# A change to a kernel

A Trainium2 kernel in Tile. Each change is traced through the code before it is run; then its result is given, and at the end why.

## The inputs

From the reference program:

~~~python
kernel_name = 'mk_gnn_preln_d1_gnn_r8_e49cb8'
_drawn_inputs = setup_inputs
def setup_inputs(seed: int=0):
    np.random.seed(seed)
    _w = jnp.asarray
    def _rec_inputs():
        import jax
        import jax.numpy as jnp
        _gk = jax.random.key(seed)
        x = -0.0003713 + 1 * jax.random.normal(jax.random.fold_in(_gk, 1), (6250, 256), jnp.float32)
        src = jax.random.randint(jax.random.fold_in(_gk, 2), (100000,), 0, 6250, jnp.int32)
        dst = jax.random.randint(jax.random.fold_in(_gk, 3), (100000,), 0, 6250, jnp.int32)
        _o = jnp.argsort(dst, stable=True)
        src = src[_o]
        dst = dst[_o]
        return (x, src, dst)
    x, src, dst = _rec_inputs()
    def _L0_gnn_setup():
        import jax, jax.numpy as jnp
        import numpy as np
        N = 6250
        E = 100000
        C = 256
        NOUT = 64
        NL = 4
        def _glorot(key, shape):
            fan_in, fan_out = (shape[-2], shape[-1])
            lim = np.sqrt(6.0 / (fan_in + fan_out)).astype(np.float32)
            return jax.random.uniform(key, shape, jnp.float32, -lim, lim)
        key = jax.random.key(seed)
        ks = jax.random.split(key, 16)
        inp = {'x': jax.random.normal(ks[0], (N, C), jnp.float32), 'src': jax.random.randint(ks[1], (E,), 0, N, jnp.int32), 'dst': jax.random.randint(ks[2], (E,), 0, N, jnp.int32), 'W1s': _glorot(ks[3], (NL - 1, C, C)), 'b1s': jax.random.normal(ks[4], (NL - 1, C), jnp.float32) * 0.01, 'W2s': _glorot(ks[5], (NL - 1, C, C)), 'b2s': jax.random.normal(ks[6], (NL - 1, C), jnp.float32) * 0.01, 'W3s': _glorot(ks[7], (NL - 1, C, C)), 'b3s': jax.random.normal(ks[8], (NL - 1, C), jnp.float32) * 0.01, 'cW1': _glorot(ks[9], (C, C)), 'cb1': jax.random.normal(ks[10], (C,), jnp.float32) * 0.01, 'cW2': _glorot(ks[11], (C, NOUT)), 'cb2': jax.random.normal(ks[12], (NOUT,), jnp.float32) * 0.01, 'cW3': _glorot(ks[13], (NOUT, C)), 'cb3': jax.random.normal(ks[14], (C,), jnp.float32) * 0.01}
        return inp
    _L0_gnn_all = _L0_gnn_setup()
    _L0_gnn_in = {k: v for k, v in _L0_gnn_all.items() if k in ('W1s', 'b1s', 'W2s', 'b2s', 'W3s', 'b3s', 'cW1', 'cb1', 'cW2', 'cb2', 'cW3', 'cb3')}
    del _L0_gnn_all
    return {'x': x, 'src': src, 'dst': dst, 'L0_gnn_W1s': _L0_gnn_in['W1s'], 'L0_gnn_b1s': _L0_gnn_in['b1s'], 'L0_gnn_W2s': _L0_gnn_in['W2s'], 'L0_gnn_b2s': _L0_gnn_in['b2s'], 'L0_gnn_W3s': _L0_gnn_in['W3s'], 'L0_gnn_b3s': _L0_gnn_in['b3s'], 'L0_gnn_cW1': _L0_gnn_in['cW1'], 'L0_gnn_cb1': _L0_gnn_in['cb1'], 'L0_gnn_cW2': _L0_gnn_in['cW2'], 'L0_gnn_cb2': _L0_gnn_in['cb2'], 'L0_gnn_cW3': _L0_gnn_in['cW3'], 'L0_gnn_cb3': _L0_gnn_in['cb3']}
def setup_inputs(seed=0):
    import zlib
    import numpy as np
    out = dict(_drawn_inputs(seed))
    spreads = {}
    factors = {'x': 36.531,
     'L0_gnn_b1s': 64.0,
     'L0_gnn_b2s': 39.015,
     'L0_gnn_b3s': 29.823,
     'L0_gnn_cb1': 200.0,
     'L0_gnn_cb2': 200.0,
     'L0_gnn_cb3': 200.0}
    for name, (base, spread) in spreads.items():
        noise = np.random.default_rng([zlib.crc32(name.encode()), seed]).standard_normal(out[name].shape)
        drawn = base * np.exp(spread * noise) if base else spread * noise
        out[name] = jnp.asarray(drawn.astype(out[name].dtype))
    for name, factor in factors.items():
        out[name] = (out[name] * factor).astype(out[name].dtype)
    return out
~~~

## The kernel

This version passes the check below. Parts that the changes do not touch are left out, as marked.

~~~python
from contextlib import ExitStack
import concourse.bass as bass
import concourse.tile as tile
from concourse import mybir
from concourse.masks import make_identity
from concourse._compat import with_exitstack
F32 = mybir.dt.float32
I32 = mybir.dt.int32
U8 = mybir.dt.uint8
F32R = mybir.dt.float32r
BF16 = mybir.dt.bfloat16
AF = mybir.ActivationFunctionType
OP = mybir.AluOpType
PSUM = bass.MemoryType.PSUM
DRAM = bass.MemoryType.DRAM
P = 128
# ... lines 17 to 36 left out
):
# ... lines 38 to 40 left out
    NLAYER = W1s.shape[0]
    NOUT = cW2.shape[1]
    EPS = 1e-5
    KC = C // P
    NT = -(-N // P)
    LAST = N - (NT - 1) * P
    EC = -(-E // P)
    NB = NT + 1
# ... lines 49 to 51 left out
    AHEAD = 8
    GN = 4
    groups = [(t, min(GN, NT - t)) for t in range(0, NT, GN)]
    const = ctx.enter_context(tc.tile_pool(name="const", bufs=1))
# ... lines 56 to 69 left out
    slots = dram.tile([P * NSLOT, 1], I32, name="slots")
# ... lines 71 to 83 left out
    def load_x(pool, t0, n):
        xt = pool.tile([P, GN, C], F32, name="xt", bufs=3)
# ... lines 86 to 90 left out
    def norm_relu(pool):
        for t0, n in groups:
            xt = load_x(pool, t0, n)
# ... lines 94 to 107 left out
    with tc.tile_pool(name="prep", bufs=1) as prep, tc.tile_pool(
        name="norm", bufs=2
    ) as norm, tc.tile_pool(
        name="prep_ps", bufs=2, space=PSUM
    ) as pps, tc.tile_pool(name="prep_ps1", bufs=1, space=PSUM) as pps1:
# ... lines 113 to 133 left out
        hi = prep.tile([P, EC], F32, name="hi")
# ... lines 135 to 146 left out
        before = prep.tile([P, P], F32, name="before")
        nc.vector.tensor_scalar(before, before_i, 0.0, None, op0=OP.is_gt)
# ... lines 149 to 161 left out
        tiles = prep.tile([P, NB], F32, name="tiles")
        nc.vector.tensor_copy(tiles, tiles_i)
        ends = prep.tile([P, NB], F32, name="ends")
# ... lines 165 to 169 left out
        nc.tensor.matmul(prior, before, cnt, start=True, stop=True)
# ... lines 171 to 180 left out
        first = prep.tile([P, 1], F32, name="first")
# ... lines 182 to 197 left out
        slot = prep.tile([P, EC], I32, name="slot")
# ... lines 199 to 201 left out
        nc.vector.tensor_scalar(slot, slot, 7, None, op0=OP.arith_shift_right)
        addr = prep.tile([P, EC], I32, name="addr")
        nc.vector.scalar_tensor_tensor(addr, lane, float(NSLOT), slot, op0=OP.mult, op1=OP.add)
# ... lines 205 to 216 left out
        held = prep.tile([P, NSLOT], I32, name="held")
# ... lines 218 to 224 left out
        nc.vector.tensor_scalar(idx, held, 7, None, op0=OP.arith_shift_right)
# ... lines 226 to 246 left out
    layers = []
# ... lines 248 to 257 left out
    work = ctx.enter_context(tc.tile_pool(name="work", bufs=2))
    gath = ctx.enter_context(tc.tile_pool(name="gath", bufs=24))
    hots = ctx.enter_context(tc.tile_pool(name="hots", bufs=AHEAD + 4))
    ps_e = ctx.enter_context(tc.tile_pool(name="ps_e", bufs=3, space=PSUM))
    ps_m = ctx.enter_context(tc.tile_pool(name="ps_m", bufs=5, space=PSUM))
    def aggregate(table):
        rows, hot, at = {}, {}, {}
        def ready(j):
# ... lines 266 to 272 left out
        with tc.manual_schedule(engines={mybir.EngineType.DVE}):
            for j in range(AHEAD):
                ready(j)
            for j in range(NTILE):
                if j % GR == 0:
                    _, at = nc.values_load_multi_w_load_instructions(
# ... lines 279 to 298 left out
    def mlp(weights, mid, table):
        w1, b1, w2, b2, w3, b3 = weights
        for t0, n in groups:
            width = n * P
            ht = work.tile([P, KC, GN * P], F32, name="ht")
            for c in range(KC):
                ps = ps_m.tile([P, GN * P], F32, name="ps")
                for i in range(n):
                    nc.tensor.transpose(ps[:, i * P:(i + 1) * P],
                                        acc3[:, t0 + i, c * P:(c + 1) * P], ident)
                nc.vector.tensor_copy(ht[:, c, :width], ps[:, :width])
            h1 = dense(ht, KC, w1, b1, C, width, "h1")
            h2 = dense(h1, KC, w2, b2, mid, width, "h2")
            if table is None:
                xt = load_x(work, t0, n)
                nc.gpsimd.tensor_tensor(xt[:, :n, :], xt[:, :n, :],
                                        b3[:, None, :].to_broadcast([P, n, C]), OP.add)
                o = work.tile([P, GN, C], F32, name="o")
            for i in range(0, n, 2):
                m = min(2, n - i)
                ps = ps_m.tile([P, 2, C], F32, name="ps")
                for q in range(m):
                    cols = slice((i + q) * P, (i + q + 1) * P)
                    if table is None:
                        nc.tensor.matmul(ps[:, q, :], h2[:mid, 0, cols], w3, start=True, stop=True)
                    else:
                        for c in range(KC):
                            nc.tensor.matmul(ps[:, q, :], h2[:, c, cols], w3[:, c, :],
                                             start=(c == 0), stop=(c == KC - 1))
                if table is None:
                    nc.vector.tensor_tensor(o[:, i:i + m, :], ps[:, :m, :], xt[:, i:i + m, :], OP.add)
                else:
                    nc.vector.tensor_tensor(acc3[:, t0 + i:t0 + i + m, :], ps[:, :m, :],
                                            b3[:, None, :].to_broadcast([P, m, C]), OP.add)
            if table is None:
                rows_io(out, t0, n, o, False)
            else:
                rows_io(table, t0, n, acc3[:, t0:t0 + n, :], False)
    for l in range(NLAYER):
        aggregate(tables[l])
        mlp(layers[l], C, tables[l + 1])
    aggregate(tables[NLAYER])
    mlp(head, NOUT, None)
@with_exitstack
def sorted_edges(
    ctx: ExitStack,
# ... lines 345 to 362 left out
):
# ... lines 364 to 366 left out
    NLAYER = W1s.shape[0]
    NOUT = cW2.shape[1]
    EPS = 1e-5
    KC = C // P
    NT = -(-N // P)
    LAST = N - (NT - 1) * P
    GD = 4
    NSUB = 2 * NT
    GSUB = 64 // GD
    HW = NT * GD
    W = 512
    AHEAD = 3
    BATCH = 4
    Q = P // 4
    TS = 9
    T = 2 * TS
    CUT = (3, 5)
    ROUNDS = [(3, 3), (4, 4), (0, 5), (1, 6), (2, 7), (None, 8)]
    EB = -(-E // P)
    NEAR = 11 * P
# ... lines 387 to 397 stand in the diff
    const = ctx.enter_context(tc.tile_pool(name="const", bufs=1))
    dram = ctx.enter_context(tc.tile_pool(name="dram", bufs=1, space=DRAM))
    ps_g = ctx.enter_context(tc.tile_pool(name="ps_g", bufs=1, space=PSUM))
    ps_m = ctx.enter_context(tc.tile_pool(name="ps_m", bufs=2, space=PSUM))
    XY = const.tile([P, NT, 2 * C], F32R, name="XY")
    ident = const.tile([P, P], F32, name="ident")
    ident_r = const.tile([P, P], F32R, name="ident_r")
    cT = const.tile([P, GSUB, NSUB - S0], BF16, name="cT")
    loT = const.tile([P, GSUB, NSUB - S0], BF16, name="loT")
    idx = const.tile([P, left[NQ]], I32, name="idx")
    rel = const.tile([P, left[NQ]], F32, name="rel")
# ... lines 409 to 412 left out
    tables = [dram.tile([N, C], F32, name=f"table{l}") for l in range(NLAYER + 1)]
    w31d = [dram.tile([P, (KC + 1) * C], F32, name=f"w31_{l}") for l in range(NLAYER)]
    mats = [dram.tile([P, NT * n * P], U8, name=f"mat{p}") for p, (_, n) in enumerate(panels)]
    def rows_io(ap, t0, n, sb, load):
        whole = n if t0 + n < NT or LAST == P else n - 1
        if whole:
            d = ap[t0 * P:(t0 + whole) * P, :].rearrange("(t p) c -> p t c", p=P)
            s = sb[:, :whole, :]
            nc.sync.dma_start(out=s if load else d, in_=d if load else s)
        if whole < n:
            for r0, r1 in ((0, LAST // 16 * 16), (LAST // 16 * 16, LAST)):
                d = ap[(t0 + whole) * P + r0:(t0 + whole) * P + r1, :]
# ... lines 425 to 431 left out
    def load_biases(pool):
        R = 3 * NLAYER + 2
# ... lines 434 to 441 left out
        bias = const.tile([P, KC, R], F32, name="bias")
        def turn():
# ... lines 444 to 447 left out
            nc.scalar.copy(bias, ps[:, :KC * R].rearrange("p (k r) -> p k r", k=KC))
        n = NLAYER + 1
        return turn, ([bias[:, :, l] for l in range(n)],
                      [bias[:, :, n + l] for l in range(NLAYER)] + [bias[:, :, R - 1]],
                      [bias[:, :, n + NLAYER + l] for l in range(NLAYER)])
    def fused(pool, w3_aps, w1_aps):
        loaded = []
        def load(l):
            if l < NLAYER:
                loaded.append((load_w("w3", w3_aps[l], pool, nc.scalar, bufs=2),
# ... lines 458 to 461 left out
        for l in range(NLAYER):
# ... lines 463 to 484 left out
    def look(pool):
        firsts_i = pool.tile([1, EB], I32, name="near_i", bufs=1)
        with nc.allow_non_contiguous_dma(reason="each tile's first destination"):
# ... lines 488 to 490 left out
        run = pool.tile([P, EC + 1], I32, name="run", bufs=1)
# ... lines 492 to 502 left out
        edge = pool.tile([P, GSUB + 1], F32, name="edge", bufs=1)
        nc.gpsimd.iota(edge, pattern=[[-GD, GSUB + 1]], base=0, channel_multiplier=0,
                       allow_small_or_imprecise_dtypes=True)
        nc.gpsimd.tensor_scalar(edge, edge, 0.5, None, op0=OP.add)
        firsts = pool.tile([1, EB], F32, name="near", bufs=1)
# ... lines 508 to 510 left out
        for h in range(2):
# ... lines 512 to 515 left out
            nc.vector.tensor_scalar(junk[:NSUB, e0:e1], ps[:NSUB, :e1 - e0], low[:NSUB, 0:1], None,
                                    op0=OP.is_lt, op1=OP.add, accum_out=half[:NSUB, h:h + 1])
        at = pool.tile([P, 1], F32, name="at_f", bufs=1)
        nc.vector.tensor_tensor(at[:NSUB], half[:NSUB, 0:1], half[:NSUB, 1:2], OP.add)
        nc.vector.tensor_scalar(at[:NSUB], at[:NSUB], -1.0, float(P), op0=OP.add, op1=OP.mult)
        nc.vector.tensor_scalar(at[:NSUB], at[:NSUB], 0.0, float(E - NEAR), op0=OP.max, op1=OP.min)
        at_i = pool.tile([P, 1], I32, name="at_i", bufs=1)
        nc.vector.tensor_copy(at_i[:NSUB], at[:NSUB])
        near_i = pool.tile([P, NEAR], I32, name="near_i", bufs=1)
        nc.gpsimd.indirect_dma_start(
            out=near_i[:NSUB, :], out_offset=None, in_=dst.rearrange("(o e) -> o e", o=1),
# ... lines 527 to 533 stand in the diff
        nc.gpsimd.iota(place, pattern=[[0, 1]], base=0, channel_multiplier=P,
                       allow_small_or_imprecise_dtypes=True)
        node = pool.tile([P, GSUB], F32, name="node", bufs=1)
        nc.gpsimd.iota(node, pattern=[[GD, GSUB]], base=0, channel_multiplier=64,
                       allow_small_or_imprecise_dtypes=True)
        yield
        near = pool.tile([P, NEAR], F32, name="near", bufs=1)
        nc.vector.tensor_scalar(near[:NSUB], near_i[:NSUB], low[:NSUB, 0:1], None, op0=OP.subtract)
        less = pool.tile([P, GSUB + 1], F32, name="less", bufs=1)
        junk2 = pool.tile([P, NEAR], BF16, name="junk2", bufs=1)
        DV = 11
        for q in range(GSUB + 1):
            if q < DV:
                nc.vector.tensor_scalar(junk[:NSUB], near[:NSUB], float(GD * q), None,
                                        op0=OP.is_lt, op1=OP.add, accum_out=less[:NSUB, q:q + 1])
            else:
                nc.scalar.activation(junk2[:NSUB], near[:NSUB], AF.Sign, bias=edge[:NSUB, q:q + 1],
                                     accum_out=less[:NSUB, q:q + 1])
                yield
        nc.vector.tensor_scalar(less[:NSUB, DV:], less[:NSUB, DV:], -0.5, float(NEAR // 2),
                                op0=OP.mult, op1=OP.add)
        first = pool.tile([P, GSUB + 1], F32, name="first", bufs=1)
        nc.vector.tensor_scalar(first[:NSUB], less[:NSUB], at[:NSUB, 0:1], None, op0=OP.add)
        starts = pool.tile([NSUB, GSUB], I32, name="starts", bufs=1)
        nc.vector.tensor_scalar(starts, first[:NSUB, :GSUB], float(E - P), None, op0=OP.min)
        wd = pool.tile([P, GSUB, P], I32, name="wd", bufs=1)
        ws = pool.tile([P, GSUB, P], I32, name="ws", bufs=1)
        for q in range(GSUB):
            for w, e in ((wd, dst), (ws, src)):
# ... lines 563 to 567 left out
        sel = pool.tile([P, NQ, PW], F32, name="near_i", bufs=1)
        some = pool.tile([P, NQ, PW], F32, name="rel", bufs=1)
        nc.vector.tensor_copy(both[:NSUB, 0:1], first[:NSUB, 0:1])
        nc.vector.tensor_copy(both[:NSUB, 1:2], low[:NSUB])
        nc.vector.tensor_scalar(some[:NSUB], place_i[:NSUB], float(TS - 1), None, op0=OP.is_le)
        nc.vector.scalar_tensor_tensor(sel[:NSUB], place_i[:NSUB], 0.0, some[:NSUB],
                                       op0=OP.is_ge, op1=OP.mult)
        ps = ps_m.tile([P, W], F32, name="ps")
        for q in range(NQ):
            nc.tensor.matmul(ps[:PW, 2 * q:2 * q + 2], sel[:NSUB, q, :], both[:NSUB, :],
                             start=True, stop=True)
        spread = pool.tile([P, NQ, 2], F32, name="spread", bufs=1)
        nc.vector.tensor_copy(spread[:PW], ps[:PW, :2 * NQ].rearrange("p (q t) -> p q t", t=2))
        part = pool.tile([P, NQ], F32, name="part", bufs=1)
        nc.vector.scalar_tensor_tensor(part[:PW], spread[:PW, :, 1], float(-T), spread[:PW, :, 0],
                                       op0=OP.mult, op1=OP.add)
        for q, (b, _) in enumerate(gone):
            nc.vector.tensor_scalar(part[:PW, q:q + 1], part[:PW, q:q + 1], place[:PW, 0:1],
                                    float(T * P * b), op0=OP.add, op1=OP.add)
        skip = pool.tile([P, NQ], F32, name="skip", bufs=1)
        nc.vector.tensor_scalar(skip[:PW], part[:PW], float(E - P), None, op0=OP.min)
        from_i = pool.tile([P, NQ], I32, name="from_i", bufs=1)
        nc.vector.tensor_copy(from_i[:PW], skip[:PW])
        nc.vector.tensor_tensor(skip[:PW], part[:PW], skip[:PW], OP.subtract)
        base = pool.tile([P, NQ], F32, name="base", bufs=1)
        nc.vector.tensor_scalar(base[:PW], spread[:PW, :, 1], -1.0, None, op0=OP.add)
        gds = pool.tile([P, 2, NQ, P], I32, name="near_i", bufs=1)
        gd, gs = gds[:, 0], gds[:, 1]
        for q, (_, n) in enumerate(gone):
# ... lines 597 to 602 left out
        H = GSUB // 4
        for q0 in range(0, GSUB, H):
            cut = slice(q0, q0 + H)
            r = pool.tile([P, H, P], F32, name="rel", bufs=1)
            f = pool.tile([P, H, P], F32, name="f", bufs=1)
            hi = pool.tile([P, H, P], I32, name="hi", bufs=1)
            nc.vector.tensor_tensor(r[:NSUB], wd[:NSUB, cut, :],
                                    node[:NSUB, cut, None].to_broadcast([NSUB, H, P]), OP.subtract)
            nc.vector.tensor_scalar(hi[:NSUB], ws[:NSUB, cut, :], 5, ~3, op0=OP.arith_shift_right,
                                    op1=OP.bitwise_and)
            nc.vector.scalar_tensor_tensor(f[:NSUB], r[:NSUB], 1.0, hi[:NSUB],
                                           op0=OP.add, op1=OP.add)
# ... lines 615 to 618 left out
            hi = pool.tile([P, H, P], I32, name="hi", bufs=1)
            nc.vector.tensor_scalar(hi[:NSUB], ws[:NSUB, cut, :], P - 1, None, op0=OP.bitwise_and)
            nc.scalar.copy(f[:NSUB], hi[:NSUB])
            for t, o in ((r, cT), (f, loT)):
                for i in range(0, H, 4):
                    ps = ps_m.tile([P, W], F32, name="ps")
                    for k in range(4):
                        nc.tensor.transpose(ps[:, k * NSUB:(k + 1) * NSUB], t[:NSUB, i + k, :],
                                            ident[:NSUB, :NSUB])
# ... lines 628 to 635 stand in the diff
            nc.vector.scalar_tensor_tensor(fd[:n * T, q, :], colf[:n * T], skip[:n * T, q:q + 1],
                                           fd[:n * T, q, :], op0=OP.is_ge, op1=OP.mult)
            nc.scalar.copy(fs[:n * T, q, :], gs[:n * T, q, :])
        for t, o in ((fd, rel), (fs, idx)):
            ps = ps_m.tile([P, W], F32, name="ps")
            for q, (_, n) in enumerate(gone):
                nc.tensor.transpose(ps[:, left[q]:left[q + 1]], t[:n * T, q, :],
                                    ident[:n * T, :n * T])
            if o is rel:
                nc.vector.tensor_scalar(o, ps[:, :left[NQ]], -1.0, None, op0=OP.add)
            else:
                nc.vector.tensor_copy(o, ps[:, :left[NQ]])
# ... lines 648 to 650 left out
        down = pool.tile([P, EC], F32, name="near", bufs=1)
        nc.vector.tensor_tensor(down, run[:, 1:EC + 1], run[:, :EC], OP.is_lt)
        nc.vector.tensor_reduce(wrong[:, 0:1], down, axis=mybir.AxisListType.X, op=OP.max)
        size = pool.tile([P, GSUB], F32, name="size", bufs=1)
        nc.vector.tensor_tensor(size[:NSUB], less[:NSUB, 1:], less[:NSUB, :GSUB], OP.subtract)
# ... lines 656 to 658 left out
        nc.vector.tensor_scalar(wrong[:NSUB, 2:3], less[:NSUB, GSUB:], float(NEAR), None,
                                op0=OP.is_ge)
        nc.vector.scalar_tensor_tensor(wrong[:NSUB, 2:3], first[:NSUB, GSUB:], float(E),
                                       wrong[:NSUB, 2:3], op0=OP.is_lt, op1=OP.mult)
        nc.vector.tensor_scalar(size[:NSUB, 0:1], less[:NSUB, GSUB:], less[:NSUB, 0:1],
# ... lines 664 to 673 left out
        nc.vector.tensor_reduce(total, bad[:1, :4], axis=mybir.AxisListType.X, op=OP.add)
        nc.vector.tensor_scalar(good, total, 0.0, None, op0=OP.is_equal)
        yield
    def normed(pool, ps_t, ps_z):
        G = 6
# ... lines 679 to 684 left out
        def load(t0):
            n = min(G, NT - t0)
            xs[t0] = pool.tile([P, G, C], F32, name="xs", bufs=4)
            if t0 + n == NT and LAST < P:
                nc.gpsimd.memset(xs[t0][:, n - 1, :], 0.0)
            rows_io(x, t0, n, xs[t0], True)
        def moments(s):
# ... lines 692 to 696 left out
            if (i0 + n) % G == 0 or i0 + n == NT:
                t0 = (i0 + n - 1) // G * G
                std = pool.tile([P, G], F32, name="std", bufs=2)
                m = i0 + n - t0
                nc.scalar.activation(std[:, :m], mv[:, t0:t0 + m, 1], AF.Sqrt, bias=eps)
                nc.vector.reciprocal(rstd[:, t0:t0 + m], std[:, :m])
                nc.vector.scalar_tensor_tensor(shift[:, t0:t0 + m], mv[:, t0:t0 + m, 0], -1.0,
                                               rstd[:, t0:t0 + m], op0=OP.mult, op1=OP.mult)
        def scale(s):
            i0, n = pairs[s]
            h[s] = pool.tile([P, 2, C], F32, name="h", bufs=2)
            for i in range(i0, i0 + n):
                nc.scalar.activation(h[s][:, i - i0, :], xs[i // G * G][:, i % G, :], AF.Relu,
                                     bias=shift[:, i:i + 1], scale=rstd[:, i:i + 1])
        def turn(s):
            n = pairs[s][1]
            hs = h.pop(s)
            pt = ps_t.tile([P, W], F32, name="agg")
# ... lines 715 to 743 left out
        for t0 in range(0, 4 * G, G):
# ... lines 745 to 757 left out
    with tc.manual_schedule():
        with tc.tile_pool(name="prep", bufs=2) as prep, tc.tile_pool(
            name="ps_t", bufs=2, space=PSUM
        ) as ps_t, tc.tile_pool(name="ps_z", bufs=2, space=PSUM) as ps_z:
# ... lines 762 to 788 left out
        work = ctx.enter_context(tc.tile_pool(name="work", bufs=1))
        mat = {}
        weights = {}
        def load_weights(l):
            w2 = load_w("w2", W2s[l] if l < NLAYER else cW2, work, nc.sync)
            if l < NLAYER:
# ... lines 795 to 804 left out
        batches = [(p, s, q0) for p, (b0, n) in enumerate(panels)
                   for s in range(2 * b0, 2 * (b0 + n)) for q0 in range(0, GSUB, BATCH)]
        hot = {}
        def low_hot(hots, k):
            if k < len(batches):
                p, s, q0 = batches[k]
                lo = hots.tile([P, BATCH, P], BF16, name="lo", bufs=2)
# ... lines 812 to 816 left out
        def high_hot(hots, k):
            if k < len(batches):
                p, s, q0 = batches[k]
                hi = hots.tile([P, BATCH, HW], BF16, name="hi", bufs=2)
                nc.vector.tensor_tensor(
                    hi, cols[:, None, :].to_broadcast([P, BATCH, HW]),
                    cT[:, q0:q0 + BATCH, s - S0:s - S0 + 1].to_broadcast([P, BATCH, HW]),
                    OP.is_equal)
                hot[k].append(hi)
        def build(p, hots, ats, ps_b):
            b0, n = panels[p]
            at = ats.tile([P, NT, W], U8, name="at", bufs=2)
            mat[0, p] = [at[:, j, :] for j in range(NT)]
            step = 0
            for k, (pk, s, q0) in enumerate(batches):
                if pk != p:
                    continue
                lo, hi = hot.pop(k)
                for q in range(0, BATCH, 2):
                    if q == 0:
                        low_hot(hots, k + 1)
                    elif q == 2:
                        high_hot(hots, k + 1)
                    bp = ps_b.tile([P, W], F32, name="bp")
                    for i in range(2):
                        nc.tensor.matmul(bp[:, i * HW:(i + 1) * HW], lo[:, q + i, :],
                                         hi[:, q + i, :], start=True, stop=True)
                    d = (s - 2 * b0) * 64 + (q0 + q) * GD
                    o = at[:, :, d:d + 2 * GD].rearrange("p h (i d) -> p h i d", i=2)
                    v = bp[:, :2 * HW].rearrange("p (i h d) -> p h i d", i=2, d=GD)
                    step += 1
                    if step % 4:
                        nc.scalar.copy(o, v)
                    else:
                        nc.vector.tensor_copy(o, v)
                    yield
            for i in range(n):
                own = at[:, b0 + i, i * P:(i + 1) * P]
                nc.vector.tensor_tensor(own, own, ident, OP.add)
            nc.sync.dma_start(out=mats[p].rearrange("p (h d) -> p h d", h=NT), in_=at[:, :, :n * P])
            yield
        CH = 7
        def fetch(l, p, c):
            w = panels[p][1] * P
            at = chunks.tile([P, CH * W], U8, name="at", bufs=5)
            nc.sync.dma_start(out=at[:, :CH * w], in_=mats[p][:, c * CH * w:(c + 1) * CH * w])
            mat.setdefault((l, p), []).extend(at[:, j * w:(j + 1) * w] for j in range(CH))
        due, now, free = [], [0], [0]
        def later(n, fn):
            due.append((now[0] + n, fn))
        def tick():
            now[0] += 1
            run = [f for t, f in due if t <= now[0]]
# ... lines 870 to 876 stand in the diff
            later(1, lambda: nc.vector.tensor_tensor(XY[:, j:j + m, C:], z[:, :m, :],
# ... lines 878 to 895 stand in the diff
                    h2.append(work.tile([P, KC, W], F32, name="h2"))
                ps = ps_m.tile([P, W], F32, name="ps")
                for c in range(KC):
                    nc.tensor.matmul(ps[:mp, :w], weights[l][0][:, c, i * P:i * P + mp],
                                     h1[:, c, :w], start=(c == 0), stop=(c == KC - 1))
                later(2, lambda: nc.scalar.activation(h2[0][:mp, i, :w], ps[:mp, :w], AF.Relu,
                                                      bias=b2[l][:mp, i:i + 1]))
            def third(i):
                m = min(2, n - i)
                w3 = weights[l][1]
# ... lines 906 to 912 stand in the diff
                ps = ps_m.tile([P, W], F32, name="ps")
                for q in range(m):
                    nodes = slice((i + q) * P, (i + q + 1) * P)
                    o = ps[:, q * C:(q + 1) * C]
                    if end:
                        nc.tensor.matmul(o, h2[0][:mp, 0, nodes], w3[0], start=True, stop=True)
                    else:
                        for c in range(KC):
                            nc.tensor.matmul(o, h2[0][:, c, nodes], w3[:, c, :],
                                             start=(c == 0), stop=(c == KC - 1))
                v = ps[:, :m * C].rearrange("p (q c) -> p q c", c=C)
                if end:
                    z = late.tile([P, 2, C], F32, name="z", bufs=2)
                    later(2, lambda: nc.vector.tensor_tensor(z[:, :m, :], v, xt[:, :m, :], OP.add))
                    later(4, lambda: rows_io(out, b0 + i, m, z, False))
                    return
                z = work.tile([P, 2, C], F32, name="zz", bufs=3)
                later(2, lambda: nc.vector.tensor_tensor(
                    z[:, :m, :], v, w3[:, KC:, :].to_broadcast([P, m, C]), OP.add))
                def store():
                    rows_io(tables[l + 1], b0 + i, m, z, False)
                    blocks = range(b0 + i, b0 + i + m)
                    kept.update((l, j) for j in blocks)
                    if all((l, j) in used for j in blocks):
                        split(b0 + i, m, z)
                    else:
                        for j in blocks:
                            reload(l, j)
# ... lines 941 to 969 stand in the diff
                            o = self.blocks[g][3] + h * TS + k
                            nc.gpsimd.indirect_dma_start(
                                out=t, out_offset=None, in_=tables[self.l][:, :],
                                in_offset=bass.IndirectOffsetOnAxis(ap=idx[:, o:o + 1], axis=0),
                            )
                    self.sent += 1
            def advance(self):
# ... lines 977 to 985 stand in the diff
                g, rounds = self.visits[v]
                o = self.blocks[g][3]
                self.hots = {}
                for r in rounds:
                    hot = work.tile([P, 2, 2, Q], F32, name="hot", bufs=6)
                    for i, k in enumerate(ROUNDS[r]):
                        if k is not None:
                            self.hots[r, i] = hot[:, i, :, :]
                            nc.vector.tensor_tensor(
                                hot[:, i, :, :],
                                colf[:, None, i * Q:(i + 1) * Q].to_broadcast([P, 2, Q]),
                                rel[:, o + k:o + k + TS + 1:TS, None].to_broadcast([P, 2, Q]),
                                OP.is_equal)
            def add(self):
                v = self.done
                g, rounds = self.visits[v]
                b, n, i, _ = self.blocks[g]
                if rounds[0] == 0:
# ... lines 1004 to 1008 left out
                    used.add((self.l, b + i, 0))
                    if (self.l, b + i, 1) in used:
                        used.add((self.l, b + i))
# ... lines 1012 to 1014 left out
                end = rounds[-1] == len(ROUNDS) - 1
                for r in rounds:
                    for h in range(2):
                        for m, k in enumerate(ROUNDS[r]):
                            if k is not None:
                                nc.tensor.matmul(
                                    self.sums[(2 * h + m) * Q:(2 * h + m + 1) * Q, :C],
                                    self.hots[r, m][:, h, :], self.rows[g, h, k], start=False,
                                    stop=(r == (len(ROUNDS) - 2 if m == 0 else len(ROUNDS) - 1)))
                self.done += 1
                if self.done < self.n:
                    self.one_hots(self.done)
                if end:
                    self.finish(b, n, i, self.sums)
            def finish(self, b, n, g, sums):
                u = work.tile([P, C], F32, name="u", bufs=1)
                later(1, lambda: nc.scalar.copy(u, sums[:, :C]))
                if g == 0:
                    self.h1 = work.tile([P, KC, W], F32, name="h1", bufs=2)
                h1 = self.h1
                def turn():
                    if g % 2 == 0:
                        self.pt = ps_g.tile([P, KC, 2 * P], F32, name="pt")
                    i = g % 2
# ... lines 1039 to 1060 stand in the diff
                if l and chunks is None:
                    return
                if l and j % CH == 0:
                    while len(mat.get((l, p), ())) < min(NT, j + 3 * CH):
                        fetch(l, p, len(mat.get((l, p), ())) // CH)
                    if j >= NT - 2 * CH and ready[0] + NT < len(units):
                        ln, pn, _ = units[ready[0] + NT]
                        fetch(ln, pn, len(mat.get((ln, pn), ())) // CH)
                if (l, p) not in mat:
                    return
                w = panels[p][1] * P
# ... lines 1072 to 1077 left out
                ring[ready[0]] = a
                ready[0] += 1
        def product(l, p, ps_a, beside):
            b0, n = panels[p]
            w = n * P
            agg = [ps_a.tile([P, W], F32, name="agg") for _ in range(KC)]
            built = 0
            for j in range(NT):
                u = now[0]
                tick()
                layers[l].advance()
                prepare(u + 1 + AHEAD)
                if beside is not None:
                    goal = (GSUB * panels[p + 1][1] + 1) * (j + 1) // (NT - AHEAD)
                    while built < goal:
                        next(beside, None)
                        built += 1
                a = ring.pop(u)
                for c in range(KC):
                    for half in range(2):
                        o = half * C + c * P
# ... lines 1099 to 1113 stand in the diff
            name="ats", bufs=1
        ) as ats, tc.tile_pool(name="rings", bufs=AHEAD + 1) as rings, tc.tile_pool(name="gath", bufs=8) as gath, tc.tile_pool(
            name="ps_a", bufs=2, space=PSUM
        ) as ps_a, tc.tile_pool(name="ps_b", bufs=2, space=PSUM) as ps_b:
            layers[0].begin(0)
# ... lines 1119 to 1139 stand in the diff
            layers[NLAYER].advance()
@with_exitstack
def kernel_body(
    ctx: ExitStack,
    tc: tile.TileContext,
    x: bass.AP,
    src: bass.AP,
    dst: bass.AP,
    W1s: bass.AP,
# ... lines 1149 to 1160 left out
):
    nc = tc.nc
    keep = ctx.enter_context(tc.tile_pool(name="keep", bufs=1))
    good = keep.tile([1, 1], I32, name="good")
    rest = (x, src, dst, W1s, b1s, W2s, b2s, W3s, b3s, cW1, cb1, cW2, cb2, cW3, cb3, out)
    sorted_edges(tc, good, *rest)
    done = nc.values_load(good[0:1, 0:1], min_val=0, max_val=1)
    with tc.If(done == 0):
# ... lines 1169 to 1173 left out
def kernel(**inputs):
# ... lines 1175 to 1179 left out
    for name in _INS:
        a = _np.ascontiguousarray(inputs[name])
        arrays[f"in_{name}_dram"] = a
        args.append(nc.dram_tensor(f"in_{name}_dram", a.shape, mybir.dt.from_np(a.dtype), kind="ExternalInput").ap())
    shape, dtype = _OUT
    args.append(nc.dram_tensor("out_0_dram", shape, mybir.dt.from_np(_np.dtype(dtype)), kind="ExternalOutput").ap())
# ... lines 1186 to 1189 left out
~~~

## The check

Each version is built for the chip and then run in the instruction-level simulator with its race detector on. The run must end, and the outputs must be finite and agree with the reference within bounds. A version can fail by a data race, a semaphore race, a deadlock, NaN or inf, wrong values, a read of memory that it has not written, or a refusal by the build. The simulator fills memory that was never written with NaN and refuses most reads of bytes that still belong to an earlier tile. Tile gives a tile its slot at its first write; tiles of one tag take their slots in the order in which the code first writes them, while other ready work may be reordered; a deadlock over slots is found when the kernel is built. The race detector takes semaphore waits and drains, with what follows from them, as order. Queue order serves between TensorE's matmuls and transposes, except in the row-tile case below; on another engine it does not order a compute instruction's write after an earlier compute instruction's read, whatever the distance. It also counts as data races, when nothing orders them, two engines on one PSUM bank and 32-partition quadrant, reads included; two matmuls from different row tiles of one tiling mode into one bank and quadrant; and two Pool instructions in which different Q7 cores both read or both write the same 16 partitions, the cores being counted from each operand's start partition. A wait on an engine's compute instruction covers its earlier compute instructions. Most reads of SBUF or PSUM bytes last written under another tensor's name are refused, padding included.

## Change 1, to the kernel above

~~~diff
--- before.py
+++ after.py
@@ -387,11 +387,11 @@
     EC = 892
     FULL = 112
     assert NSUB < P and FULL * EC < E <= FULL * EC + EC + 1
-    gone = [(0, 4), (4, 4), (8, 4), (12, 4), (41, 4)]
-    panels = [(16, 3), (19, 3), (22, 3), (25, 4), (29, 4), (33, 4), (37, 4), (45, 4)]
+    gone = [(0, 4), (4, 4), (8, 4), (12, 4), (16, 3), (44, 4), (48, 1)]
+    panels = [(19, 3), (22, 4), (26, 4), (30, 4), (34, 3), (37, 3), (40, 4), (44, 4)]
     S0 = 2 * panels[0][0]
-    assert sorted([b + i for b, n in gone for i in range(n)]
-                  + [b + i for b, n in panels for i in range(n)]) == list(range(NT))
+    assert gone[-2] == panels[-1] and sorted(
+        b + i for b, n in gone[:-2] + gone[-1:] + panels for i in range(n)) == list(range(NT))
     NQ = len(gone)
     PW = 4 * T
     left = [T * sum(n for _, n in gone[:q]) for q in range(NQ + 1)]
@@ -527,7 +527,7 @@
             in_offset=bass.IndirectOffsetOnAxis(ap=at_i[:NSUB, 0:1], axis=1),
         )
         yield
-        place_i = pool.tile([P, NQ, PW], I32, name="place_i", bufs=1)
+        place_i = pool.tile([P, NQ, PW], I32, name="hi", bufs=1)
         for q, (b, _) in enumerate(gone):
             nc.gpsimd.iota(place_i[:, q, :], pattern=[[1, PW]], base=T * b, channel_multiplier=-TS)
         place = pool.tile([P, 1], F32, name="place", bufs=1)
@@ -628,8 +628,8 @@
                     nc.scalar.copy(o[:, q0 + i:q0 + i + 4, :],
                                    ps[:, :4 * NSUB].rearrange("p (q s) -> p q s", q=4)[:, :, S0:])
             yield
-        fd = pool.tile([P, NQ, P], F32, name="rel", bufs=1)
-        fs = pool.tile([P, NQ, P], F32, name="f", bufs=1)
+        fd = pool.tile([P, NQ, P], F32, name="wd", bufs=1)
+        fs = pool.tile([P, NQ, P], F32, name="near", bufs=1)
         for q, (_, n) in enumerate(gone):
             nc.vector.tensor_scalar(fd[:n * T, q, :], gd[:n * T, q, :], base[:n * T, q:q + 1], None,
                                     op0=OP.subtract)
@@ -870,7 +870,7 @@
             due[:] = [(t, f) for t, f in due if t > now[0]]
             for f in run:
                 f()
-        used, kept = set(), set()
+        used, kept, wanted, lent = set(), set(), [], [0]
         BACK = 3
         def split(j, m, z):
             nc.scalar.copy(XY[:, j:j + m, :C], z[:, :m, :])
@@ -878,18 +878,30 @@
                                                      XY[:, j:j + m, :C].bitcast(F32), OP.subtract))
         def reload(l, j):
             if (l, j) in used and (l, j) in kept and l < NLAYER:
+                wanted.append((l, j))
+                bring()
+        def bring():
+            while wanted and lent[0] < BACK:
+                l, j = wanted.pop(0)
+                lent[0] += 1
                 z = work.tile([P, 1, C], F32, name="back", bufs=BACK)
                 if j == NT - 1 and LAST < P:
-                    nc.gpsimd.memset(z, 0.0)
+                    nc.vector.memset(z, 0.0)
                 rows_io(tables[l + 1], j, 1, z, True)
-                later(5, lambda: split(j, 1, z))
-        def mlp(l, b0, n, h1):
+                def back(j=j, z=z):
+                    split(j, 1, z)
+                    later(1, given)
+                later(5, back)
+        def given():
+            lent[0] -= 1
+            bring()
+        def mlp(l, b0, n, h1, hurry):
             w = n * P
             end = l == NLAYER
             mid = NOUT if end else C
             mp = min(mid, P)
-            start = max(now[0] + 2, free[0])
-            free[0] = start + 8
+            start = max(now[0] + 2 - hurry, free[0])
+            free[0] = start + (5 + (n + 1) // 2 if hurry else 8)
             h2 = []
             def second(i):
                 if i == 0:
@@ -906,7 +918,7 @@
                 if end:
                     xt = late.tile([P, 2, C], F32, name="xt", bufs=3)
                     if b0 + i + m == NT and LAST < P:
-                        nc.gpsimd.memset(xt[:, m - 1, :], 0.0)
+                        nc.vector.memset(xt[:, m - 1, :], 0.0)
                     rows_io(x, b0 + i, m, xt, True)
                     nc.vector.tensor_tensor(xt[:, :m, :], xt[:, :m, :],
                                             w3[1][:, None, :].to_broadcast([P, m, C]), OP.add)
@@ -941,29 +953,38 @@
                     if sum(1 for k, _ in kept if k == l) == NT:
                         layers[l + 1].begin(now[0])
                         later(1, lambda: load_weights(l + 1))
-                later(3, store)
+                later(3 - hurry, store)
             def at(t, fn):
                 due.append((t, fn))
             for i in range(-(-mid // P)):
                 at(start + i, lambda i=i: second(i))
             for i in range(0, n, 2):
-                at(start + 5 + i // 2, lambda i=i: third(i))
+                at(start + 5 - hurry + i // 2, lambda i=i: third(i))
         class Gathered:
             def __init__(self, l):
                 self.l, self.sent, self.done = l, 0, 0
                 self.first = None
-                self.last = (l + 1) * len(panels) * NT - TAIL
+                self.end = ends[l] - TAIL
                 self.blocks = [(b, n, i, left[q] + i * T)
-                               for q, (b, n) in enumerate(gone) for i in range(n)]
+                               for q, (b, n) in enumerate(gone) for i in range(n)
+                               if l == 0 or (b, n) != panels[-1]]
+                self.alone = {b + i for b, n, i, _ in self.blocks}
                 self.visits = [(g, rounds) for g in range(len(self.blocks)) for rounds in VISITS[l > 0]]
                 self.n = len(self.visits)
                 self.rows = {}
+                self.upto = [0]
+                for _, rounds in self.visits:
+                    self.upto.append(self.upto[-1] + 2 * len(self.tiles(rounds)))
+            @staticmethod
+            def tiles(rounds):
+                return sorted({k for r in rounds for k in ROUNDS[r] if k is not None})
             def begin(self, t):
-                self.first = t
+                self.first = when[t] + LEAD
+                self.pace = (when[self.end] - self.first) / (self.upto[-1] - self.upto[1])
             def send(self, upto):
                 while self.sent < min(upto, self.n):
                     g, rounds = self.visits[self.sent]
-                    for k in sorted({k for r in rounds for k in ROUNDS[r] if k is not None}):
+                    for k in self.tiles(rounds):
                         for h in range(2):
                             t = gath.tile([P, C], F32, name="rows")
                             self.rows[g, h, k] = t
@@ -977,9 +998,8 @@
                 if self.first is None:
                     return
                 self.send(self.done + ahead[0])
-                t0 = self.first + LEAD
-                while self.done < self.n and now[0] >= t0 + (
-                        self.last - t0) * self.done // (self.n - 1):
+                while self.done < self.n and when[min(now[0], len(units))] >= self.first + (
+                        self.upto[self.done + 1] - self.upto[1]) * self.pace:
                     self.add()
                     self.send(self.done + ahead[0])
             def one_hots(self, v):
@@ -1039,22 +1059,28 @@
                     for c in range(KC):
                         nc.tensor.transpose(self.pt[:, c, i * P:(i + 1) * P],
                                             u[:, c * P:(c + 1) * P], ident)
-                    if i == 1:
+                    if i == 1 or g == n - 1:
                         for c in range(KC):
-                            nc.scalar.activation(h1[:, c, g // 2 * 2 * P:][:, :2 * P],
-                                                 self.pt[:, c, :], AF.Relu,
+                            nc.scalar.activation(h1[:, c, (g - i) * P:(g + 1) * P],
+                                                 self.pt[:, c, :(i + 1) * P], AF.Relu,
                                                  bias=b1[self.l][:, c:c + 1])
                     if g == n - 1:
-                        mlp(self.l, b, n, h1)
-                later(3, turn)
-        units = [(l, p, j) for l in range(NLAYER + 1) for p in range(len(panels))
-                 for j in range(NT)]
-        alone = [b + i for b, n in gone for i in range(n)]
+                        mlp(self.l, b, n, h1, b == gone[-1][0])
+                later(2 if b == gone[-1][0] else 3, turn)
+        PRE = GSUB * panels[0][1] // 2
+        last = [len(panels) - 1 - (l == 0) for l in range(NLAYER + 1)]
+        units = [(0, -1, j) for j in range(PRE)] + [
+            (l, p, j) for l in range(NLAYER + 1) for p in range(last[l] + 1) for j in range(NT)]
         ahead = [2]
-        LEAD, TAIL = 12, 10
+        LEAD, TAIL = 75, 8
+        ends = [PRE + NT * sum(k + 1 for k in last[:l + 1]) for l in range(NLAYER + 1)]
+        when = [0.0]
+        for l, p, _ in units:
+            beside = panels[p + 1][1] / 3 if l == 0 and p >= 0 else 0
+            when.append(when[-1] + (panels[p][1] + 2 + beside if p >= 0 else 7))
         VISITS = [[[0, 1], [2], [3], [4], [5]], [[0, 1, 2], [3, 4, 5]]]
         layers = [Gathered(l) for l in range(NLAYER + 1)]
-        ready, ring = [0], {}
+        ready, ring = [PRE], {}
         def prepare(u):
             while ready[0] < min(u, len(units)):
                 l, p, j = units[ready[0]]
@@ -1099,15 +1125,21 @@
                         nc.tensor.matmul(agg[c][:, :w], XY[:, j, o:o + P], a[:, :w],
                                          start=(j == 0 and half == 0),
                                          stop=(j == NT - 1 and half == 1))
-                if p == len(panels) - 1:
+                if p == last[l]:
                     used.add((l, j, 1))
-                    if (l, j, 0) in used or j not in alone:
+                    if (l, j, 0) in used or j not in layers[l].alone:
                         used.add((l, j))
                         reload(l, j)
             h1 = work.tile([P, KC, W], F32, name="h1", bufs=2)
+            hurry = p == last[l]
             for c in range(KC):
-                nc.scalar.activation(h1[:, c, :w], agg[c][:, :w], AF.Relu, bias=b1[l][:, c:c + 1])
-            mlp(l, b0, n, h1)
+                if hurry and c:
+                    nc.vector.tensor_scalar(h1[:, c, :w], agg[c][:, :w], b1[l][:, c:c + 1], 0.0,
+                                            op0=OP.add, op1=OP.max)
+                else:
+                    nc.scalar.activation(h1[:, c, :w], agg[c][:, :w], AF.Relu,
+                                         bias=b1[l][:, c:c + 1])
+            mlp(l, b0, n, h1, hurry)
         chunks = None
         load_weights(0)
         with tc.tile_pool(name="hots", bufs=1) as hots, tc.tile_pool(
@@ -1119,21 +1151,24 @@
             layers[0].send(ahead[0])
             low_hot(hots, 0)
             high_hot(hots, 0)
-            for _ in build(0, hots, ats, ps_b):
-                pass
-            for p in range(len(panels)):
-                beside = build(p + 1, hots, ats, ps_b) if p + 1 < len(panels) else None
+            for i, _ in enumerate(build(0, hots, ats, ps_b)):
+                if i % 2 and now[0] < PRE:
+                    tick()
+                    layers[0].advance()
+            assert now[0] == PRE
+            for p in range(last[0] + 1):
+                beside = build(p + 1, hots, ats, ps_b)
                 product(0, p, ps_a, beside)
-                for _ in beside or ():
+                for _ in beside:
                     pass
         late = ctx.enter_context(tc.tile_pool(name="late", bufs=1))
         rings = ctx.enter_context(tc.tile_pool(name="rings2", bufs=AHEAD + 4))
         chunks = ctx.enter_context(tc.tile_pool(name="chunks", bufs=1))
-        gath = ctx.enter_context(tc.tile_pool(name="gath2", bufs=27))
+        gath = ctx.enter_context(tc.tile_pool(name="gath2", bufs=26))
         ps_a = ctx.enter_context(tc.tile_pool(name="ps_a2", bufs=4, space=PSUM))
         ahead[0] = 3
         for l in range(1, NLAYER + 1):
-            for p in range(len(panels)):
+            for p in range(last[l] + 1):
                 product(l, p, ps_a, None)
         while due:
             tick()
~~~

### Trace

**Step 1, hunks in order.**
- `gone` has 7 groups, `panels` 8. NQ, `left`, S0, `idx`, `rel`, `cT`, `loT` and `mats` are resized.
- `place_i` moves to tag `hi`, `fd` to `wd`, `fs` to `near`.
- `wanted`/`lent` throttle the three `back` buffers. The memsets of `back` and `xt` move from Pool to DVE.
- `mlp` gains `hurry`, with shorter delays.
- `Gathered` gets per-layer blocks and pacing by `when`.
- `finish` handles odd group sizes.
- `units` gains PRE entries and `last[l]` ends each layer.
- `product` relus half of h1 on DVE on the last panel.
- `build(0)` now ticks. `gath2` goes from 27 to 26.

**Step 2, coverage.** NT = 49, LAST = 106, NSUB = 98. `gone[:-2]` covers 0..18, `gone[-1]` 48, panels 19..47: 19+1+29 = 49, and `gone[-2] == panels[-1]` = (44,4). The assert holds. `left` = 0,72,144,216,288,342,414,432. The transposes fill 432 fp32 columns, under the 512 of one bank. S0 = 38, so `s - S0` runs 0..57 for panels inside 60 columns.

**Step 3, group (48,1).** Does selection go past the last sub-block? `place_i` = 864 + i − 9p. For i ≥ 18 it asks for p ≥ 98, so `sel` is zero and `spread` is 0. `part` is then large, `skip` is clamped to E−P by `OP.min`, and `from_i` stays in range. Later uses read only `[:n * T]` = 18 rows. For i < 18, part = first + 128(i − 9h), as needed. Tiles past E get a skip of 128 or more, and `is_ge` masks them to rel = −1. The gather loop filling `gds` and part of the `wrong` test are left out.

**Step 4, tags in prep.**
- `hi`: `place_i` is 7·72·4 = 2016 B, `hi` 2048 B. `some` and `sel` read it before the first `hi` write.
- `wd`: 8192 B, `fd` 3584 B. The last printed read of wd, `nc.vector.tensor_tensor(r[:NSUB], wd[...`, precedes `fd`.
- `near`: 5632 B, `fs` 3584 B. The Sign reads precede `fs`, and the transposes reading `fs` precede `down`.
- The readers take `[:n * T]`, which the `fd` and `fs` writers cover.
- Space: near_i +1536, place_i −1440, rel and f −512 each; const +576−384. Growth is negligible, and gath2 loses 1024 B.

**Step 5, PRE.** PRE = 16·3//2 = 24. Panel 0 has 6·4 = 24 batches, two yields each, plus one: i = 0..48. Odd i gives 24 ticks, so `assert now[0] == PRE` holds. `ready = [PRE]` then matches u = 24 at `ring.pop(u)`. Layer 0 products run p = 0..6 and `build(p + 1)` reaches 7, so `mats[7]` is stored before layer 1 fetches it. `units` has 24+343+3·392 = 1543 entries; ends = 367, 759, 1151, 1543.

**Step 6, several visits per tick?** Two blocks in one tick would need the single `sums` slot of `ps_g` before `later(1` issues the copy that frees it. Layer 0: when[359] ≈ 2445, first = 75, tiles 24·18−4 = 428, pace ≈ 5.54. A four-tile visit needs 22 and the last one 11, while a tick adds at most 7.33. The next block starts at least three ticks after a finish. Later layers: pace about 5.7, visits of 8 or 10 tiles, ticks of 5 or 6. That closes it.

**Step 7, throttled reloads.** Can `product(l+1, 0)` reach XY[j] before `split` was issued? That would give stale values. Let B be the first unit of the last panel. Block j is wanted at now = B+1+j. A buffer is lent for 6 ticks: `later(5, back)`, then `given` one later, behind the Y half in `due`. Queue entry m = 3a+b is brought at B+1+6a+b, with Y issued at B+7+6a+b. The read of block m comes at B+50+m. So 3a ≤ 43, and m ≤ 44 is in time.
- Layers above 0: panels 0..6 and the gathered blocks give at most 0..43; m = 43 has a = 14, Y at B+92, read at B+93. Blocks 44..47 split directly from `store`.
- Layer 0 (B = 318): 0..39 queue first and 40..43 go direct. Blocks 44..47 are stored near 359–360 and used at 363–366, entries 40..43: Y at 404, 405, 409, 410 against reads at 412..415.
- Block 48: last add about 359, turn 361, start 362, third 366, store 368, with used set at 367: direct.

The margin is thin but positive.

**Step 8, hurried mlp.** second(1) at start+1, its relu at start+3, thirds at start+4 and +5, z add at +2, store at `later(3 - hurry` = +2. The z add is appended to `due` first, so it precedes the store. `free` = start+7 for n = 4 and +6 for n = 1, after the last read of h2. Panel 6: start = max(368, 368). No h2 overlap arises.

**Step 9, h1 and pt.** n = 3: at g = 2, i = 0, h1 columns 256:384 are filled from pt[:, c, :128]. n = 1 fills 0:128. Every column of `:w` is written. A gathered h1 lives from the turn of g = 1 to mlp: about 30 ticks plus mlp in layer 0, about 37 plus 7 later, under 49. At most one panel tile joins it in two slots.

**Step 10, gathers.** Visits of 10, 8 and 10 tiles make 28 outstanding against 26 slots. Could Pool block a memset that PE needs? The old 27 also fell short, with one waiting gather instead of two; both wait on matmuls of the current visit. The moved memsets take the printed Pool work off that path: `nc.vector.memset(z, 0.0)`. The cast filling `ring` is left out. Layer 0: 4+4 = 8 tiles in 8 slots.

**Step 11, used and last block.** In layer 0, 44..47 are in `alone`; later they leave both `blocks` and `alone`, so `used` completes for each j once. Block 48 with n = 1 makes `whole` 0, guarded by `if whole`. `back` padding is zeroed before its load.

**Step 12, DVE half of h1.** `tensor_scalar` reads one PSUM tensor and a [P,1] pointer scalar and writes SBUF fp32: legal. The Trainium skill's PSUM page makes two engines on one bank and quadrant an error; agg[0] and agg[1] are separate tiles, hence separate banks.

**Step 13, forecast.** No fault found. By step 7's bound the riskiest new access is XY[:, 43] in the next layer's first panel, at worst one tick after its Y half; `later(1, given)` fixes that rate and the count closes it. The left-out ring cast and validity test leave some doubt. The kernel is expected to pass.

Verdict before the run: it passes the check (chance of passing: 81 in 100).

### Result

The version passed the check. It also gave the right result on a Trainium2 chip.

## Why change 1 passed

A near version deadlocked:

~~~text
DeadlockException: Deadlock detected!
Tile back_9609 (needed by I-9610, InstDMACopy from kernel.py::421) is waiting for a slot of tag 'back' (without tag= or offset=, a tile's tag is its name) of pool 'work' (bufs=3); all of that tag's slots are held by back_9573, back_9592, back_9599.
If the tiles on a line above must be live at the same time, raise bufs= for their tag or give some of them another tag.
  line 1209, in kernel: with tile.TileContext(nc) as tc:
~~~

From that version to this one:

~~~diff
--- before.py
+++ after.py
@@ -871,5 +871,5 @@
             for f in run:
                 f()
-        used, kept = set(), set()
+        used, kept, wanted, lent = set(), set(), [], [0]
         BACK = 3
         def split(j, m, z):
@@ -879,9 +879,21 @@
         def reload(l, j):
             if (l, j) in used and (l, j) in kept and l < NLAYER:
+                wanted.append((l, j))
+                bring()
+        def bring():
+            while wanted and lent[0] < BACK:
+                l, j = wanted.pop(0)
+                lent[0] += 1
                 z = work.tile([P, 1, C], F32, name="back", bufs=BACK)
                 if j == NT - 1 and LAST < P:
-                    nc.gpsimd.memset(z, 0.0)
+                    nc.vector.memset(z, 0.0)
                 rows_io(tables[l + 1], j, 1, z, True)
-                later(5, lambda: split(j, 1, z))
+                def back(j=j, z=z):
+                    split(j, 1, z)
+                    later(1, given)
+                later(5, back)
+        def given():
+            lent[0] -= 1
+            bring()
         def mlp(l, b0, n, h1, hurry):
             w = n * P
@@ -907,5 +919,5 @@
                     xt = late.tile([P, 2, C], F32, name="xt", bufs=3)
                     if b0 + i + m == NT and LAST < P:
-                        nc.gpsimd.memset(xt[:, m - 1, :], 0.0)
+                        nc.vector.memset(xt[:, m - 1, :], 0.0)
                     rows_io(x, b0 + i, m, xt, True)
                     nc.vector.tensor_tensor(xt[:, :m, :], xt[:, :m, :],
~~~

The riskiest place is the three-slot `back` tag. In the near version every `reload` at once wrote a new tile by `rows_io(tables[l + 1], j, 1, z, True)`, while its reader was deferred by `later(5, lambda: split(j, 1, z))`. `product` can call `reload` every tick, so a fourth load is issued before the first tile's last reader.

The message fits that: back_9609, needed by an InstDMACopy, waits while back_9573, back_9592 and back_9599 hold all three slots. That load is on `nc.sync`, the queue that also carries `fetch` and the stores. Likely cycle: a matrix chunk behind the blocked load is needed by ACT or DVE work ahead of the split that would free a slot. The message does not name this chain.

Here `while wanted and lent[0] < BACK` holds the load back, and `later(1, given)` runs after the Y-half entry in `due`. A fourth load is therefore issued only after both readers of an earlier tile, so its slot wait points only at earlier instructions. The rule comes from the message and the code. The kernel before the change also issued five ticks ahead on three slots; the printed lines do not show what saved it. Whether the DVE memsets were needed is not run; the message names a DMA.

The trace in hindsight. Step 7 decided it only partly. It bounded the throttle correctly (at worst Y half at B+92, read at B+93), but asked only whether XY would be stale, not why the loads had to be held back. Step 10 looked for a blocked queue on Pool alone and never on `nc.sync`, where the near version's load stuck.

One number is off. Step 6, "pace about 5.7": layer 1 has 45·49 = 2205, less 48 for TAIL, 40 for a begin at tick 375 and 75 for LEAD, giving 2042 over 352 tiles, or 5.8. Its conclusion stands.

Steps 3 and 10 leave left-out lines open (the `gds` loop, the validity test, the ring cast); the pass settles them for the simulator, and the correct chip output for that run.

To carry over. When a load into a small tag is issued now and its reader is deferred by ticks, count tiles issued before the first one's last reader, and check what else waits on the load's queue. A counter returned only after that reader is issued, as `given` does here, keeps the slot wait pointing backwards.
